# A change to a kernel

A Trainium2 kernel in raw Bass. Each change is traced through the code before it is run; then its result is given, and at the end why.

## The inputs

From the reference program:

~~~python
kernel_name = 'mk_vit_tower_postln_d1_tok_img512_r4_fbab72'
~~~

The reference program's inputs, by name, type and shape:

~~~text
x: float32 [64, 84, 84, 3]
L0_tok_conv_w: float32 [16, 16, 15, 128]
L0_tok_conv_b: float32 [128]
L0_tok_gamma: float32 [128]
L0_tok_beta: float32 [128]
L0_tok_dense_w: float32 [128, 128]
L0_tok_dense_b: float32 [128]
L0_attn_K1_w: float32 [128, 128]
L0_attn_K1_b: float32 [128]
L0_attn_Q1_w: float32 [128, 128]
L0_attn_K2_w: float32 [128, 128]
L0_attn_K2_b: float32 [128]
L0_attn_Q2_w: float32 [128, 128]
L0_attn_V_w: float32 [128, 128]
L0_attn_lambda_q1: float32 [8, 1]
L0_attn_lambda_k1: float32 [8, 1]
L0_attn_lambda_q2: float32 [8, 1]
L0_attn_lambda_k2: float32 [8, 1]
L0_attn_gn_w: float32 [128]
L0_attn_gn_b: float32 [128]
L0_attn_out_w: float32 [128, 128]
L0_attn_out_b: float32 [128]
L0_ffn_gfc1_w: float32 [128, 128]
L0_ffn_gfc1_b: float32 [128]
L0_ffn_gfc2_w: float32 [8, 128]
L0_ffn_gfc2_b: float32 [8]
L0_ffn_W1: float32 [512, 128]
L0_ffn_b1: float32 [512]
L0_ffn_W2: float32 [128, 512]
L0_ffn_b2: float32 [128]
L0_ffn_ln_g: float32 [128]
L0_ffn_ln_b: float32 [128]
L0_ffn_tv_W1: float32 [8, 512, 128]
L0_ffn_tv_b1: float32 [8, 512]
L0_ffn_tv_W2: float32 [8, 128, 512]
L0_ffn_tv_b2: float32 [8, 128]
L0_ffn_tv_ln_g: float32 [8, 128]
L0_ffn_tv_ln_b: float32 [8, 128]
~~~

## The kernel

This version passes the check below. Parts that the changes do not touch are left out, as marked.

~~~python
import concourse.bass as bass
from concourse import mybir
from contextlib import ExitStack
P = 128
NI, NS = 64, 25
NTOK = NI * NS
D, H, HD = 128, 8, 16
F, NE = 512, 8
KT = 8
NSH = 5
TM = 128
ST = 2 * TM
NSTEP = -(-NTOK // ST)
NTILE = -(-NTOK // TM)
NQ = 4
QI, QT = NI // NQ, NTOK // NQ
NG = NI // 4
NC = F // P
PAD = 8
TP = NTOK + PAD
NPS = NG // 2
NJ = 2
SJ = P // NJ
TERMS = [(0, 0), (0, 1), (0, 2), (1, 0), (1, 1), (2, 0)]
RE = NE * NJ
RB = len(TERMS) * RE
R = RB + 3 * NJ
WROW = NC * SJ * P
NU = P // RE
HE, HB = WROW // NU // 2, NJ * WROW // P // 2
HS = HE + HB
_COLS = [("dense_w", 128), ("q1", 128), ("k1", 128), ("q2", 128), ("k2", 128), ("v", 128), ("o", 128),
# ... lines 33 to 40 left out
NCONST = _at
def step_tokens(s):
    n = min(ST, NTOK - s * ST)
    return n, min(n, TM), -(-n // TM)
def build(nc, cst_d, wconv_d, xcol_d, tvw_d, sce_d, scb_d, out_d):
    f32 = mybir.dt.float32
    bf16 = mybir.dt.bfloat16
    ALU = mybir.AluOpType
    ACT = mybir.ActivationFunctionType
    AX = mybir.AxisListType
    ctx = ExitStack()
    with ctx:
        def sb(name, cols, rows=P, dt=f32):
            return ctx.enter_context(nc.sbuf_tensor(name, [rows, cols], dt))
        def sem(name):
            return ctx.enter_context(nc.semaphore(name))
# ... lines 57 to 60 left out
        stage = sb("stage", HS)
        part = [sb(f"part{i}", HS, P, bf16) for i in range(3)]
        t1 = sb("t1", NG * P)
        t2 = sb("t2", TP)
        t3 = sb("t3", TP)
        t4 = sb("t4", NG * P)
        t5 = sb("t5", NG * P)
        t6 = sb("t6", NG * P)
        PS = ctx.enter_context(nc.psum_tensor("PS", [P, 8, 512], f32))
        def C(name, rows=P):
            a, b = COL[name]
            return cst[0:rows, a:b]
        def xs(s):
            n = step_tokens(s)[0]
            return arena[:, KT * ST * s:KT * ST * s + KT * n].rearrange("p (k n) -> p k n", k=KT)
# ... lines 76 to 78 left out
        def take(n):
            at[0] += n
            assert at[0] <= 2 * NI * P
            return arena[:, at[0] - n:at[0]]
# ... lines 83 to 85 left out
        UC = 4 * 2 * 2 * NS
        E = take(4 * UC).rearrange("p (u c) -> p u c", u=4)
# ... lines 88 to 91 left out
        wm = [arena[:, i * NI * P:(i + 1) * NI * P].rearrange("p (b m) -> p b m", b=NI) for i in range(2)]
        hidv = hid[:, :].rearrange("p (c n) -> p c n", c=NC)
# ... lines 94 to 98 left out
        gtok = t5[0:R, 0:NI * 32].rearrange("p (b q) -> p b q", b=NI)
# ... lines 100 to 107 left out
        lexp = sb("lexp", 2 * H)
        neglam = sb("neglam", 2 * H)
        kb = sb("kb", 4)
        epsc = sb("epsc", 2)
        obias = sb("obias", 1)
        lnaff = sb("lnaff", 2 * D)
        st = [sb(f"st{i}", NG * 6) for i in range(4)]
        mv = [sb(f"mv{i}", NG * 2) for i in range(4)]
        sd = [sb(f"sd{i}", NG) for i in range(4)]
        rs = [sb(f"rs{i}", NG) for i in range(4)]
        w_loaded = [sem(f"w_loaded{i}") for i in range(2)]
        x_loaded = [sem(f"x_loaded{i}") for i in range(NSTEP)]
        cst_loaded = sem("cst_loaded")
        stage_loaded = [sem(f"stage_loaded{i}") for i in range(4)]
        part_done = [sem(f"part_done{i}") for i in range(3)]
        rest_done = sem("rest_done")
        scratch_written = [sem(f"scratch_written{i}") for i in range(4)]
        wrow_loaded = [sem(f"wrow_loaded{i}") for i in range(2)]
# ... lines 126 to 131 left out
        sd_done = [sem(f"sd_done{i}") for i in range(4)]
        rstd_done = [sem(f"rstd_done{i}") for i in range(4)]
        norm_done = [sem(f"norm_done{i}") for i in range(4)]
# ... lines 135 to 188 left out
        merged = [sem("merged_by_dve"), sem("merged_by_act")]
        applied = sem("applied")
        pre_done = sem("pre_done")
        htok_ready = sem("htok_ready")
        htrans_done = sem("htrans_done")
        biased = sem("biased")
        hid_ready = sem("hid_ready")
        ffn_done = sem("ffn_done")
        res_ready = sem("res_ready")
        x2b_ready = sem("x2b_ready")
        aff_part = sem("aff_part")
        aff_done = sem("aff_done")
        ident = C("ident")
        steps_for = [-(-min(NTOK, QT * (c + 1)) // ST) for c in range(NQ)]
        bank2 = [4, 5, 6, 7, 0, 1, 2, 3]
        gbank = [bank2[2 * c] for c in range(NQ)]
        def tiles(L, s):
            if L == 0:
                n, rows, nt = step_tokens(s)
                return n, rows, nt, min(2 * s + nt, NTILE)
            return ST, P, 2, 2 * s + 2
        def merged_views(m):
            cc, k = m // 8, m % 8
            b0 = 2 * (m % 2)
            src = PS[:, b0:b0 + 2, :].rearrange("p n (s j b) -> p (n s) j b", j=NJ, b=NI)
            dst = wm[cc % 2].rearrange("p b (j s) -> p s j b", j=NJ)[:, 8 * k:8 * k + 8]
            return src, dst
        def weights_free(eng, cc):
            if cc - 2 < NC:
                eng.wait_ge(pre_done, NQ * (cc - 1))
            else:
                eng.wait_ge(applied, cc - 1 - NC)
        def evac_merged(eng, m):
            src, dst = merged_views(m)
            if m % 2:
                return eng.activation(dst, src, ACT.Copy)
            return eng.tensor_copy(dst, src)
        block = ctx.enter_context(nc.Block())
        @block.sync
        def _(sp):
            half = KT // 2 * NSH * D
            sp.dma_start(w5[:, 0:half], wconv_d[:, 0:half]).then_inc(w_loaded[0], 16)
            sp.dma_start(xs(0), xcol_d[0]).then_inc(x_loaded[0], 16)
            sp.dma_start(w5[:, half:2 * half], wconv_d[:, half:2 * half]).then_inc(w_loaded[1], 16)
            sp.dma_start(cst[:, :], cst_d).then_inc(cst_loaded, 16)
            for s in range(1, NSTEP):
                sp.dma_start(xs(s), xcol_d[s]).then_inc(x_loaded[s], 16)
            sp.dma_start(stage[:, :], tvw_d[0]).then_inc(stage_loaded[0], 16)
            def store_parts(h):
                m, hv = h // 2, h % 2
                for i in range(3):
                    sp.wait_ge(part_done[i], h + 1)
                    sp.dma_start(sce_d[m, i][:, hv * HE:(hv + 1) * HE], part[i][:, 0:HE]).then_inc(scratch_written[h], 16)
                    sp.dma_start(scb_d[m, i][:, hv * HB:(hv + 1) * HB], part[i][:, HE:HS]).then_inc(scratch_written[h], 16)
                if h < 3:
                    sp.dma_start(stage[:, :], tvw_d[h + 1]).then_inc(stage_loaded[h + 1], 16)
            def load_rows(cc):
                m, c, slot = cc // NC, cc % NC, cc % 2
                if cc >= 2:
                    sp.wait_ge(merge_done, 8 * (cc - 1))
                row = 0
                for i in range(3):
                    copies = sum(t[0] == i for t in TERMS)
                    src = sce_d[m, i].rearrange("(r u) n -> r (u n)", u=NU)[:, c * SJ * P:(c + 1) * SJ * P]
                    for _ in range(copies):
                        sp.dma_start(wrow[row:row + RE, slot * SJ * P:(slot + 1) * SJ * P], src).then_inc(wrow_loaded[slot], 16)
                        row += RE
                src = scb_d[m].rearrange("i (j u) n -> (i j) (u n)", j=NJ)[:, c * SJ * P:(c + 1) * SJ * P]
                sp.dma_start(wrow[RB:R, slot * SJ * P:(slot + 1) * SJ * P], src).then_inc(wrow_loaded[slot], 16)
            for m in range(2):
                store_parts(2 * m)
                store_parts(2 * m + 1)
                if m == 0:
                    for h in range(2):
                        sp.wait_ge(scratch_written[h], 16 * 6)
                    load_rows(0)
                    load_rows(1)
            for h in range(2, 4):
                sp.wait_ge(scratch_written[h], 16 * 6)
            for cc in range(2, 2 * NC):
                load_rows(cc)
            out_v = out_d.rearrange("(g i q) d -> i q g d", i=4, q=NS)
            for s in range(0, NPS, 2):
                sp.wait_ge(norm_done[3], 2 * (s + 2))
                for i in range(4):
                    src = t5[32 * i:32 * i + NS, s * ST:(s + 2) * ST].rearrange("p (g d) -> p g d", d=D)
                    sp.dma_start(out_v[i][:, 2 * s:2 * s + 4, :], src).then_inc(stored, 16)
            sp.wait_ge(stored, 16 * 4 * (NPS // 2))
        @block.gpsimd
        def _(pool):
            pool.memset(epsc[:, 0:1], 1e-3).then_inc(eps_set, 1)
            pool.memset(epsc[:, 1:2], 1e-5).then_inc(eps_set, 1)
            pool.memset(t2[:, NTOK:NTOK + PAD], 0.0).then_inc(pads_set, 1)
            pool.memset(lamw[:, :], 1.0).then_inc(eps_set, 1)
            pool.memset(t3[:, NTOK:TP], 0.0).then_inc(pads_set, 1)
            pool.wait_ge(cst_loaded, 16)
            for w, name in enumerate(("k1_b", "k2_b")):
                for m, mask in enumerate(("even", "odd")):
                    pool.tensor_tensor(kb[:, 2 * w + m:2 * w + m + 1], C(name), C(mask), ALU.mult).then_inc(kb_ready, 1)
            pool.wait_ge(conv_done, NSTEP)
            for b in range(2):
                pool.memset(qT[b][:, NTOK:TP], 0.0).then_inc(pads_set, 1)
            pool.memset(t4[:, NTOK:TP], 0.0).then_inc(pads_set, 1)
            def split(h):
                pool.wait_ge(part_done[0], h + 1)
                pool.tensor_tensor(stage[:, :], stage[:, :], part[0][:, :], ALU.subtract).then_inc(rest_done, 1)
                pool.wait_ge(part_done[1], h + 1)
                if h >= 1:
                    pool.wait_ge(scratch_written[h - 1], 16 * 6)
                pool.tensor_tensor(part[2][:, :], stage[:, :], part[1][:, :], ALU.subtract).then_inc(part_done[2], 1)
            split(0)
            pool.wait_ge(neglam_ready, 2)
            pool.wait_ge(eps_set, 3)
            lv = lamw[:, :].rearrange("p (r g b m) -> p r g b m", r=4, g=4, b=2)
            nl = neglam[:, H:2 * H].rearrange("p (r m) -> p r m", m=2)
            for g in range(4):
                pool.tensor_copy(lv[:, :, g, 1, :], nl).then_inc(lamw_ready, 1)
            split(1)
            pool.memset(prob[:, :, :, :, :], 0.0).then_inc(probs_zeroed, 1)
            pool.wait_ge(probs_zeroed, 1)
            pool.wait_ge(lamw_ready, 4)
            for u in range(16):
                n, r = u // 4, u % 4
                c = slice(16 * r, 16 * r + 16)
                pool.wait_ge(rec_done, u + 1)
                if u >= 4:
                    pool.wait_ge(scaled, u - 3)
                pool.tensor_tensor(wr[:, c], rec[:, c], lamw[:, c], ALU.mult).then_inc(wr_done, 1)
                pool.wait_ge(wr_done, u + 1)
                ev = E[:, r, :].rearrange("p (x k) -> p x k", k=NS)
                pool.tensor_tensor(ev, ev, wr[:, c].unsqueeze(2).to_broadcast([P, 16, NS]), ALU.mult).then_inc(scaled, 1)
                pool.wait_ge(scaled, u + 1)
                if n >= 2:
                    pool.wait_ge(probT_done, n - 1)
                e4 = E[:, r, :].rearrange("p (g b m k) -> p g b m k", g=4, b=2, k=NS)
                for m in range(2):
                    pool.tensor_tensor(prob[:, n % 2, :, 2 * r + m, 0:NS], e4[:, :, 0, m, :], e4[:, :, 1, m, :],
                                       ALU.add).then_inc(prob_done, 1)
            split(2)
            split(3)
            pool.wait_ge(trans_done[1], NPS)
            pool.memset(hidv[:, :, NTOK:TP], 0.0).then_inc(pads_set, 1)
            pool.wait_ge(res_ready, NQ)
            pool.wait_ge(lnaff_ready, 1)
            v = t6[:, :].rearrange("p (t d) -> p t d", d=D)
            pool.tensor_tensor(v, v, lnaff[:, D:2 * D].unsqueeze(1).to_broadcast([P, NG, D]), ALU.add).then_inc(x2b_ready, 1)
        @block.scalar
        def _(act):
            def ln_sd(L, s, eps):
                n, rows, nt, end = tiles(L, s)
                act.wait_ge(aggr_done[L], end)
                v = mv[L][0:rows, :].rearrange("p (t x) -> p t x", x=2)[:, 2 * s:2 * s + nt, 1]
                act.activation(sd[L][0:rows, 2 * s:2 * s + nt], v, ACT.Sqrt, bias=epsc[0:rows, eps:eps + 1]).then_inc(sd_done[L], 1)
            act.wait_ge(eps_set, 2)
            def z_evac(s):
                n = step_tokens(s)[0]
                act.wait_ge(trans_done[0], s + 1)
                act.activation(t1[:, s * ST:s * ST + n], PS[:, s, 0:n], ACT.Identity, bias=C("beta"), scale=C("gamma")).then_inc(z_ready, 1)
            for s in range(NSTEP):
                ln_sd(0, s, 0)
# ... lines 349 to 354 left out
            for c in range(NQ):
                act.wait_ge(dense_done, c + 1)
                act.activation(t2[:, c * QT:(c + 1) * QT], PS[:, c, 0:QT], ACT.Identity, bias=C("dense_b")).then_inc(h_ready, 1)
            def split(h):
                act.wait_ge(stage_loaded[h], 16)
                if h >= 1:
                    act.wait_ge(scratch_written[h - 1], 16 * 6)
                act.activation(part[0][:, :], stage[:, :], ACT.Copy).then_inc(part_done[0], 1)
                act.wait_ge(rest_done, h + 1)
                act.activation(part[1][:, :], stage[:, :], ACT.Copy).then_inc(part_done[1], 1)
            act.wait_ge(kb_ready, 4)
            for c in range(NQ):
                act.wait_ge(proj_done[0], c + 1)
                act.activation(qT[0][:, c * QT:(c + 1) * QT], PS[:, 4, 0:QT], ACT.Copy).then_inc(proj_ready[0], 1)
                act.wait_ge(proj_done[3], c + 1)
                src = PS[:, 7, 0:QT].rearrange("p (b k) -> p b k", k=NS)
                for m, mask in enumerate(("even", "odd")):
                    act.activation(kX[1][:, c * QI:(c + 1) * QI, m, :], src, ACT.Identity,
                                   bias=kb[:, 2 + m:3 + m], scale=C(mask)).then_inc(proj_ready[3], 1)
            for v in (0, 2):
                act.wait_ge(v_done, v + 1)
                act.activation(vtok[:, 4 * v:4 * v + 4, :], PS[:, 4 + v, :].rearrange("p (g c) -> p g c", g=4), ACT.Copy).then_inc(v_ready[0], 1)
            split(0)
            act.wait_ge(lprod_ready, 2)
            act.activation(lexp[:, :], lprod[:, :], ACT.Exp).then_inc(lexp_ready, 1)
            def o_part(n):
                act.wait_ge(pv_done, n + 1)
                if n >= 1:
                    act.wait_ge(o_ready, 4 * n)
                src = PS[:, 4:8, 0:4 * 2 * NS].rearrange("p i (g m q) -> p i g m q", g=4, m=2)[:, :, :, 0, :]
                act.activation(otmp, src, ACT.Copy, scale=C("even")).then_inc(otmp_done, 1)
            for u in range(16):
                act.wait_ge(shifted, u + 1)
                act.activation(E[:, u % 4, :], E[:, u % 4, :], ACT.Exp, scale=HD ** -0.5).then_inc(exp_done, 1)
                if u == 2:
                    split(1)
                if u % 4 == 3 and u >= 4:
                    o_part(u // 4 - 1)
            act.wait_ge(obias_ready, 1)
            act.wait_ge(v_done, NQ)
            act.activation(t2[:, 0:NTOK], t2[:, 0:NTOK], ACT.Identity, bias=obias[:, :]).then_inc(hb_ready, 1)
            o_part(3)
            for hf in range(2):
                c = slice(hf * NTOK // 2, (hf + 1) * NTOK // 2)
                act.wait_ge(gcent_done, hf + 1)
                act.activation(t5[:, c], t4[:, c], ACT.Square).then_inc(gsq_done, 1)
            for hf in range(2):
                b = slice(hf * NI // 2, (hf + 1) * NI // 2)
                act.wait_ge(gvar_done, hf + 1)
                act.activation(gns[:, 2, b], PS[:, 2 * hf + 1, 0:NI // 2], ACT.Sqrt, bias=epsc[:, 1:2]).then_inc(gsd_done, 1)
            def x2_evac(s):
                act.wait_ge(trans_done[1], s + 1)
                src = PS[:, bank2[s], 0:ST].rearrange("p (b q) -> p b q", q=32)[:, :, 0:NS]
                act.activation(t3[:, s * 8 * NS:(s + 1) * 8 * NS].rearrange("p (b q) -> p b q", q=NS), src, ACT.Copy).then_inc(x2_ready, 1)
            for s in range(NPS):
                ln_sd(1, s, 1)
# ... lines 411 to 416 left out
            for c in range(NQ):
                act.wait_ge(gfc1_done, c + 1)
                act.activation(t5[:, c * QT:(c + 1) * QT], PS[:, gbank[c], 0:QT], ACT.Relu, bias=C("gfc1_b")).then_inc(gh_ready, 1)
            split(3)
            def htok_evac(i):
                act.wait_ge(pre_done, i + 1)
                if i >= NQ:
                    act.wait_ge(htrans_done, i - NQ + 1)
                act.activation(t1[:, (i % NQ) * 512:(i % NQ + 1) * 512], PS[:, 4 + i % 2, :], ACT.Copy).then_inc(htok_ready, 1)
            def hidden_relu(i):
                c, q = i // NQ, i % NQ
                act.wait_ge(biased, i + 1)
                v = hidv[:, c, q * QT:(q + 1) * QT]
                act.activation(v, v, ACT.Relu).then_inc(hid_ready, 1)
            for cc in range(2 * NC):
                for k in range(4):
                    m = 8 * cc + 2 * k + 1
                    act.wait_ge(merge_done, m + 1)
                    if k == 0 and cc >= 2:
                        weights_free(act, cc)
                    evac_merged(act, m).then_inc(merged[1], 1)
                if 1 <= cc <= NC:
                    for q in range(NQ + 1):
                        if q < NQ:
                            htok_evac(NQ * (cc - 1) + q)
                        if q >= 1:
                            hidden_relu(NQ * (cc - 1) + q - 1)
            for s in range(NPS):
                ln_sd(2, s, 1)
                if s >= 1:
                    ln_sd(3, s - 1, 1)
            ln_sd(3, NPS - 1, 1)
        @block.vector
        def _(dve):
            for i in range(2):
                k = slice(i * KT // 2, (i + 1) * KT // 2)
                dve.wait_ge(w_loaded[i], 16)
                v = w5.rearrange("p (k g d) -> p k d g", k=KT, g=NSH)[:, k]
                dve.tensor_reduce(weff[:, k, :], v, AX.X, ALU.add).then_inc(weff_ready, 1)
            def ln_stats(L, s, src):
                n, rows, nt, end = tiles(L, s)
                for t in range(nt):
                    i = 2 * s + t
                    dve.bn_stats(st[L][0:rows, 6 * i:6 * i + 6], src(t, rows)).then_inc(stats_done[L], 1)
                for t in range(nt):
                    i = 2 * s + t
                    dve.wait_ge(stats_done[L], i + 1)
                    dve.bn_aggr(mv[L][0:rows, 2 * i:2 * i + 2], st[L][0:rows, 6 * i:6 * i + 6]).then_inc(aggr_done[L], 1)
            def ln_norm(L, s, src, dst):
                n, rows, nt, end = tiles(L, s)
                dve.wait_ge(sd_done[L], s + 1)
                dve.reciprocal(rs[L][0:rows, 2 * s:2 * s + nt], sd[L][0:rows, 2 * s:2 * s + nt]).then_inc(rstd_done[L], 1)
                dve.wait_ge(rstd_done[L], s + 1)
                for t in range(nt):
                    i = 2 * s + t
                    dve.tensor_scalar(dst[0:rows, i * TM:(i + 1) * TM], src(t, rows), mv[L][0:rows, 2 * i:2 * i + 1],
                                      rs[L][0:rows, i:i + 1], ALU.subtract, ALU.mult).then_inc(norm_done[L], 1)
            def bank_tile(b):
                return lambda t, rows: PS[0:rows, b, t * TM:(t + 1) * TM]
# ... lines 476 to 483 left out
            for i in range(2):
                dve.tensor_tensor(lprod[:, i * H:(i + 1) * H], lam[:, 2 * i * H:(2 * i + 1) * H],
                                  lam[:, (2 * i + 1) * H:(2 * i + 2) * H], ALU.mult).then_inc(lprod_ready, 1)
            dve.wait_ge(small_done, 1)
            dve.tensor_scalar(obias[:, :], PS[:, 7, 0:1], C("out_b"), None, ALU.add).then_inc(obias_ready, 1)
            dve.tensor_copy(lnaff[:, :], PS[:, 7, 128:128 + 2 * D]).then_inc(lnaff_ready, 1)
            dve.wait_ge(kb_ready, 4)
            for c in range(NQ):
# ... lines 492 to 505 left out
            def soft_shift(u):
                n, r = u // 4, u % 4
                c = slice(16 * r, 16 * r + 16)
                src = PS[:, r, 0:UC].rearrange("p (x k) -> p x k", k=NS)
                dve.wait_ge(scores_done, u + 1)
                dve.tensor_reduce(mx[:, c], src, AX.X, ALU.max).then_inc(max_done, 1)
                dve.wait_ge(max_done, u + 1)
                if n >= 1:
                    dve.wait_ge(prob_done, 2 * (u - 3))
                dve.tensor_tensor(E[:, r, :].rearrange("p (x k) -> p x k", k=NS), src,
                                  mx[:, c].unsqueeze(2).to_broadcast([P, 16, NS]), ALU.subtract).then_inc(shifted, 1)
            def soft_sum(u):
                r = u % 4
                c = slice(16 * r, 16 * r + 16)
                dve.wait_ge(exp_done, u + 1)
                dve.tensor_reduce(sm[:, c], E[:, r, :].rearrange("p (x k) -> p x k", k=NS), AX.X, ALU.add).then_inc(sum_done, 1)
                dve.wait_ge(sum_done, u + 1)
                if u >= 4:
                    dve.wait_ge(wr_done, u - 3)
                dve.reciprocal(rec[:, c], sm[:, c]).then_inc(rec_done, 1)
            def prob_transpose(n):
                dve.wait_ge(prob_done, 8 * (n + 1))
                if n >= 2:
                    dve.wait_ge(pv_done, n - 1)
                dve.transpose(probT[:, n % 2].rearrange("p g h q -> p (g h q)"),
                              prob[:, n % 2].rearrange("p g h k -> p (g h k)")).then_inc(probT_done, 1)
            oT = t1[:, 0:NTOK].rearrange("p (n g i q) -> p n i g q", n=NQ, g=4, i=4)
            def o_sum(n):
                dve.wait_ge(otmp_done, n + 1)
                for i in range(4):
                    src = PS[:, 4 + i, 0:4 * 2 * NS].rearrange("p (g m q) -> p g m q", g=4, m=2)[:, :, 1, :]
                    dve.scalar_tensor_tensor(out=oT[:, n, i], in0=src, scalar=C("odd"), in1=otmp[:, i],
                                             op0=ALU.mult, op1=ALU.add).then_inc(o_ready, 1)
# ... lines 539 to 548 left out
            HT, HI = NTOK // 2, NI // 2
# ... lines 550 to 565 left out
            for hf in range(2):
                b = slice(hf * HI, (hf + 1) * HI)
                dve.wait_ge(gsd_done, hf + 1)
                dve.reciprocal(gns[:, 3, b], gns[:, 2, b]).then_inc(grstd_done, 1)
                dve.wait_ge(grstd_done, hf + 1)
                v = t4[:, hf * HT:(hf + 1) * HT].rearrange("p (b k) -> p b k", k=NS)
                dve.scalar_tensor_tensor(out=v, in0=v, scalar=C("gn_w"), in1=gns[:, 3, b].unsqueeze(2).to_broadcast([P, HI, NS]),
                                         op0=ALU.mult, op1=ALU.mult).then_inc(xn_ready, 1)
            for s in range(NPS + 1):
                if s < NPS:
# ... lines 576 to 579 left out
            for c in range(NQ):
                dve.wait_ge(gh_ready, c + 1)
                dve.tensor_reduce(ghsum[:, c * QI:(c + 1) * QI], t5[:, c * QT:(c + 1) * QT].rearrange("p (b k) -> p b k", k=NS),
                                  AX.X, ALU.add).then_inc(ghsum_done, 1)
            dve.wait_ge(gfc2_done, 1)
            dve.tensor_scalar(gate1, PS[0:R, 5, 0:NI], 1.0 / NS, C("gate_b", R), ALU.mult, ALU.add).then_inc(gate1_done, 1)
            dve.wait_ge(gate1_done, 1)
            dve.tensor_copy(gpart[0][:, :], gate1).then_inc(gsplit, 1)
            dve.wait_ge(gsplit, 1)
            dve.tensor_tensor(grest, gate1, gpart[0][:, :], ALU.subtract).then_inc(gsplit, 1)
            dve.wait_ge(gsplit, 2)
            dve.tensor_copy(gpart[1][:, :], grest).then_inc(gsplit, 1)
            dve.wait_ge(gsplit, 3)
            dve.tensor_tensor(gpart[2][:, :], grest, gpart[1][:, :], ALU.subtract).then_inc(gsplit, 1)
            dve.tensor_scalar(gsel, gpart[0][:, :], C("gpart", R)[:, 0:1], None, ALU.mult).then_inc(gsplit, 1)
            for i in (1, 2):
                dve.wait_ge(gsplit, 4 + i)
                dve.scalar_tensor_tensor(out=gsel, in0=gpart[i][:, :], scalar=C("gpart", R)[:, i:i + 1], in1=gsel,
                                         op0=ALU.mult, op1=ALU.add).then_inc(gsplit, 1)
            dve.wait_ge(gsplit, 7)
            for j in range(NJ):
                dve.tensor_scalar(gates[:, j * NI:(j + 1) * NI], gsel, C("slice", R)[:, j:j + 1], None, ALU.mult).then_inc(gates_ready, 1)
            dve.wait_ge(b1_done, 1)
            dve.tensor_copy(b1m, PS[:, 7, 0:NC * NI].rearrange("p (c b) -> p c b", c=NC)).then_inc(b1_ready, 1)
            dve.wait_ge(b1_ready, 1)
            dve.tensor_copy(gtok, gate1.unsqueeze(2).to_broadcast([R, NI, 32])).then_inc(gtok_done, 1)
            def hidden_bias(i):
                c, q = i // NQ, i % NQ
                dve.wait_ge(htrans_done, i + 1)
                dve.tensor_tensor(hidv[:, c, q * QT:(q + 1) * QT].rearrange("p (b k) -> p b k", k=NS),
                                  PS[:, 6 + i % 2, :].rearrange("p (b k) -> p b k", k=32)[:, :, 0:NS],
                                  b1m[:, c, q * QI:(q + 1) * QI].unsqueeze(2).to_broadcast([P, QI, NS]), ALU.add).then_inc(biased, 1)
            for cc in range(2 * NC):
                for k in range(4):
                    m = 8 * cc + 2 * k
                    dve.wait_ge(merge_done, m + 1)
                    if k == 0 and cc >= 2:
                        weights_free(dve, cc)
                    evac_merged(dve, m).then_inc(merged[0], 1)
                if 1 <= cc <= NC:
                    for q in range(NQ):
                        hidden_bias(NQ * (cc - 1) + q)
            for q in range(NQ):
                dve.wait_ge(ffn_done, q + 1)
                dve.tensor_tensor(t4[:, q * 512:(q + 1) * 512], PS[:, 4 + q, :], t6[:, q * 512:(q + 1) * 512], ALU.add).then_inc(res_ready, 1)
            def affine(s):
                v = t4[:, s * ST:(s + 1) * ST]
                v3 = v.rearrange("p (t d) -> p t d", d=D)
                dve.wait_ge(norm_done[2], 2 * (s + 1))
                dve.tensor_tensor(v3, v3, lnaff[:, 0:D].unsqueeze(1).to_broadcast([P, 2, D]), ALU.mult).then_inc(aff_part, 1)
                dve.wait_ge(aff_part, s + 1)
                if s == 0:
                    dve.wait_ge(x2b_ready, 1)
                dve.tensor_tensor(v, v, t6[:, s * ST:(s + 1) * ST], ALU.add).then_inc(aff_done, 1)
            def t4_tile(s):
                return lambda t, rows: t4[0:rows, s * ST + t * TM:s * ST + (t + 1) * TM]
            for s in range(NPS + 2):
                if s < NPS:
                    dve.wait_ge(res_ready, s // 2 + 1)
                    ln_stats(2, s, t4_tile(s))
                if 1 <= s <= NPS:
                    ln_norm(2, s - 1, t4_tile(s - 1), t4)
                    affine(s - 1)
                    dve.wait_ge(aff_done, s)
                    ln_stats(3, s - 1, t4_tile(s - 1))
                if s >= 2:
                    ln_norm(3, s - 2, t4_tile(s - 2), t5)
        @block.tensor
        def _(pe):
            def transposes(L, s, bank, src):
                n, rows, nt, end = tiles(L, s)
                pe.wait_ge(norm_done[L], end)
                for t in range(nt):
                    i = 2 * s + t
                    mm = pe.transpose(PS[:, bank, t * TM:t * TM + rows], src[0:rows, i * TM:(i + 1) * TM], ident[0:rows, 0:rows])
                mm.then_inc(trans_done[L], 1)
            def conv(s):
                n, rows, nt = step_tokens(s)
                pe.wait_ge(x_loaded[s], 16)
                for t in range(nt):
                    for k in range(KT):
                        if s == 0 and t == 0 and k % (KT // 2) == 0:
                            pe.wait_ge(weff_ready, k // (KT // 2) + 1)
                        mm = pe.matmul(PS[0:rows, s, t * TM:(t + 1) * TM], xs(s)[:, k, t * TM:t * TM + rows], weff[:, k, :],
                                       start=(k == 0), stop=(k == KT - 1))
                mm.then_inc(conv_done, 1)
            for s in range(NSTEP):
                conv(s)
# ... lines 668 to 674 left out
            pe.matmul(PS[:, 7, 128:256], C("coef", NE + 1), C("ln_g", NE + 1), start=True, stop=True)
            pe.matmul(PS[:, 7, 256:384], C("coef", NE + 1), C("ln_b", NE + 1), start=True, stop=True).then_inc(small_done, 1)
            for c in range(NQ):
                pe.wait_ge(z_ready, steps_for[c])
                pe.matmul(PS[:, c, 0:QT], C("dense_w"), t1[:, c * QT:(c + 1) * QT], start=True, stop=True).then_inc(dense_done, 1)
            pe.wait_ge(z_ready, NSTEP)
            pe.wait_ge(obias_ready, 1)
            pe.wait_ge(lnaff_ready, 1)
            for c in range(NQ):
                pe.wait_ge(h_ready, c + 1)
                for w, name in enumerate(("q1", "k1", "q2", "k2")):
                    if c >= 1:
                        pe.wait_ge(proj_ready[w], (2 if w in (1, 3) else 1) * c)
                    pe.matmul(PS[:, 4 + w, 0:QT], C(name), t2[:, c * QT:(c + 1) * QT], start=True, stop=True).then_inc(proj_done[w], 1)
            pe.wait_ge(pads_set, 1)
            for v in range(4):
# ... lines 691 to 709 left out
            def values(n):
                pe.wait_ge(probT_done, n + 1)
                if n >= 1:
                    pe.wait_ge(o_ready, 4 * n)
                for i in range(4):
                    for g in range(4):
                        for r in range(4):
                            mm = pe.matmul(PS[32 * r:32 * r + 32, 4 + i, g * 2 * NS:(g + 1) * 2 * NS],
                                           vtok[32 * i:32 * i + 32, 4 * n + g, 32 * r:32 * r + 32],
                                           probT[32 * i:32 * i + 32, n % 2, g, 2 * r:2 * r + 2, 0:NS], start=True, stop=True)
                mm.then_inc(pv_done, 1)
            pe.wait_ge(pads_set, 5)
            pe.wait_ge(v_ready[0], 2)
# ... lines 723 to 729 left out
            HI = NI // 2
            for hf in range(2):
                pe.wait_ge(gsum_done, hf + 1)
                pe.matmul(PS[:, 2 * hf, 0:HI], C("gnsum"), gns[:, 0, hf * HI:(hf + 1) * HI], start=True, stop=True).then_inc(gmean_done, 1)
            for hf in range(2):
                pe.wait_ge(gsqsum_done, hf + 1)
                pe.matmul(PS[:, 2 * hf + 1, 0:HI], C("gnsum"), gns[:, 1, hf * HI:(hf + 1) * HI], start=True, stop=True).then_inc(gvar_done, 1)
            pe.wait_ge(hb_ready, 1)
            for s in range(NPS):
# ... lines 739 to 742 left out
                for g in range(2):
                    for i in range(4):
# ... lines 745 to 747 left out
                        mm = pe.matmul(o, t2[:, c:c + 32], ident, start=False, stop=True)
                mm.then_inc(attn_done, 1)
                if s >= 2:
                    transposes(1, s - 2, bank2[s - 2], t6)
            transposes(1, NPS - 2, bank2[NPS - 2], t6)
            transposes(1, NPS - 1, bank2[NPS - 1], t6)
            for c in range(NQ):
                pe.wait_ge(x2_ready, 2 * c + 2)
                pe.matmul(PS[:, gbank[c], 0:QT], C("gfc1"), t3[:, c * QT:(c + 1) * QT], start=True, stop=True).then_inc(gfc1_done, 1)
            pe.wait_ge(ghsum_done, NQ)
            pe.matmul(PS[0:R, 5, 0:NI], C("gfc2"), ghsum, start=True, stop=True).then_inc(gfc2_done, 1)
            pe.wait_ge(gate1_done, 1)
            for c in range(NC):
                mm = pe.matmul(PS[:, 7, c * NI:(c + 1) * NI], C("tvb1", R)[:, c * P:(c + 1) * P], gate1, start=True, stop=True)
            mm.then_inc(b1_done, 1)
            pe.wait_ge(gates_ready, NJ)
            def merge(cc):
                w = wrow[:, (cc % 2) * SJ * P:(cc % 2 + 1) * SJ * P].rearrange("p (s m) -> p s m", m=P)
                pe.wait_ge(wrow_loaded[cc % 2], 16 * (len(TERMS) + 1) * (cc // 2 + 1))
                for m in range(8 * cc, 8 * cc + 8):
                    if m >= 2:
                        pe.wait_ge(merged[m % 2], m // 2)
                    for i in range(8):
                        mm = pe.matmul(PS[:, 2 * (m % 2) + i // 4, (i % 4) * P:(i % 4 + 1) * P], w[:, 8 * (m % 8) + i, :], gates[:, :],
                                       start=True, stop=True)
                    mm.then_inc(merge_done, 1)
            def hidden_transpose(i):
                pe.wait_ge(htok_ready, i + 1)
                if i >= 2:
                    pe.wait_ge(biased, i - 1)
                for g in range(4):
                    c = (i % NQ) * 512 + g * P
                    mm = pe.transpose(PS[:, 6 + i % 2, g * P:(g + 1) * P], t1[:, c:c + P], ident)
                mm.then_inc(htrans_done, 1)
            def apply1(c):
                pe.wait_ge(merged[0], 4 * (c + 1))
                pe.wait_ge(merged[1], 4 * (c + 1))
                for q in range(NQ):
                    i = NQ * c + q
                    if i >= 2:
                        pe.wait_ge(htok_ready, i - 1)
                    for b in range(QI):
                        im = q * QI + b
                        mm = pe.matmul(PS[32 * (b % 4):32 * (b % 4) + 32, 4 + i % 2, (b // 4) * P:(b // 4 + 1) * P],
                                       t3[:, im * NS:im * NS + 32], wm[c % 2][:, im, :], start=True, stop=True)
                    mm.then_inc(pre_done, 1)
                    if q >= 1:
                        hidden_transpose(i - 1)
                hidden_transpose(NQ * c + NQ - 1)
            def apply2(c):
                pe.wait_ge(merged[0], 4 * (NC + c + 1))
                pe.wait_ge(merged[1], 4 * (NC + c + 1))
                if c == 0:
                    pe.wait_ge(hid_ready, NQ * NC)
                    pe.wait_ge(pads_set, 6)
                    pe.wait_ge(gtok_done, 1)
                for q in range(NQ):
                    if c == 0:
                        for g in range(4):
                            im = q * QI + 4 * g
                            pe.matmul(PS[:, 4 + q, g * D:(g + 1) * D], gtok[:, im:im + 4, :].rearrange("p b q -> p (b q)"),
                                      C("tvb2", R), start=(g == 0), stop=False, skip_group_check=True)
                    for b in range(QI):
                        im = q * QI + b
                        mm = pe.matmul(PS[32 * (b % 4):32 * (b % 4) + 32, 4 + q, (b // 4) * D:(b // 4 + 1) * D],
                                       hidv[:, c, im * NS:im * NS + 32], wm[c % 2][:, im, :],
                                       start=False, stop=(c == NC - 1), skip_group_check=True)
                    if c == NC - 1:
                        mm.then_inc(ffn_done, 1)
                if c < NC - 1:
                    mm.then_inc(applied, 1)
            def apply(cc):
                apply1(cc) if cc < NC else apply2(cc - NC)
            merge(0)
            for cc in range(1, 2 * NC):
                merge(cc)
                apply(cc - 1)
            apply(2 * NC - 1)
def _layout(np, i):
    f4 = np.float32
    a = {k: np.asarray(v) for k, v in i.items()}
    x = a["x"]
    xp = np.zeros((NI, x.shape[1] + 1, x.shape[2] + 1, 3), f4)
    xp[:, 1:, 1:] = x
# ... lines 832 to 853 left out
    def put(name, v):
        lo, hi = COL[name]
        v = v.reshape(v.shape[0], -1)
        assert v.shape[1] == hi - lo, name
        cst[0:v.shape[0], lo:hi] = v
# ... lines 859 to 862 left out
    def rows(tv, base, first_only):
        v = np.zeros((R, base.size), f4)
        for t in range(len(TERMS)):
            for e in range(NE):
                for j in range(NJ):
                    if not first_only or (t, j) == (0, 0):
                        v[t * RE + e * NJ + j] = tv[e]
        for k in range(3 * NJ):
            if not first_only or k == 0:
                v[RB + k] = base
        return v
# ... lines 874 to 887 left out
    put("slice", np.tile(np.eye(NJ, dtype=f4), (R // NJ, 1)))
# ... lines 889 to 899 left out
    def halves(tv, base):
        tv = tv.reshape(P, 2, HE)
        base = base.reshape(P, 2, HB)
        return [np.concatenate([tv[:, h], base[:, h]], 1) for h in range(2)]
    def w1(v):
        return v.reshape(-1, NC, NJ, SJ, D).transpose(0, 2, 1, 3, 4)
    def w2(v):
        return v.reshape(-1, NJ, SJ, NC, P).transpose(0, 1, 3, 2, 4)
# ... lines 908 to 912 left out
def kernel(**inputs):
# ... lines 914 to 920 left out
    d = {n: nc.dram_tensor(n, v.shape, f32, kind="ExternalInput").ap() for n, v in arrays.items()}
    out = nc.dram_tensor("out", (NTOK, D), f32, kind="ExternalOutput").ap()
# ... lines 923 to 925 left out
    sce = nc.dram_tensor("parts_tv", (2, 3, P, 2 * HE), bf16, kind="Internal").ap()
    scb = nc.dram_tensor("parts_base", (2, 3, P, 2 * HB), bf16, kind="Internal").ap()
# ... lines 928 to 931 left out
~~~

## The check

Each version is built for the chip and then run in the instruction-level simulator with its race detector on. The run must end, and the outputs must be finite and agree with the reference within bounds. A version can fail by a data race, a semaphore race, a deadlock, NaN or inf, wrong values, a read of memory that it has not written, or a refusal by the build. The simulator fills memory that was never written with NaN and refuses most reads of bytes that still belong to an earlier tile.

## Change 1, to the kernel above

~~~diff
--- before.py
+++ after.py
@@ -111,6 +111,7 @@
         epsc = sb("epsc", 2)
         obias = sb("obias", 1)
         lnaff = sb("lnaff", 2 * D)
+        nms = sb("nms", NG)
         st = [sb(f"st{i}", NG * 6) for i in range(4)]
         mv = [sb(f"mv{i}", NG * 2) for i in range(4)]
         sd = [sb(f"sd{i}", NG) for i in range(4)]
@@ -196,6 +197,7 @@
         ffn_done = sem("ffn_done")
         res_ready = sem("res_ready")
         x2b_ready = sem("x2b_ready")
+        shift_done = sem("shift_done")
         aff_part = sem("aff_part")
         aff_done = sem("aff_done")
         ident = C("ident")
@@ -303,7 +305,6 @@
             nl = neglam[:, H:2 * H].rearrange("p (r m) -> p r m", m=2)
             for g in range(4):
                 pool.tensor_copy(lv[:, :, g, 1, :], nl).then_inc(lamw_ready, 1)
-            split(1)
             pool.memset(prob[:, :, :, :, :], 0.0).then_inc(probs_zeroed, 1)
             pool.wait_ge(probs_zeroed, 1)
             pool.wait_ge(lamw_ready, 4)
@@ -324,14 +325,15 @@
                 for m in range(2):
                     pool.tensor_tensor(prob[:, n % 2, :, 2 * r + m, 0:NS], e4[:, :, 0, m, :], e4[:, :, 1, m, :],
                                        ALU.add).then_inc(prob_done, 1)
+            split(1)
             split(2)
             split(3)
             pool.wait_ge(trans_done[1], NPS)
             pool.memset(hidv[:, :, NTOK:TP], 0.0).then_inc(pads_set, 1)
-            pool.wait_ge(res_ready, NQ)
+            pool.wait_ge(htrans_done, NQ * NC)
             pool.wait_ge(lnaff_ready, 1)
-            v = t6[:, :].rearrange("p (t d) -> p t d", d=D)
-            pool.tensor_tensor(v, v, lnaff[:, D:2 * D].unsqueeze(1).to_broadcast([P, NG, D]), ALU.add).then_inc(x2b_ready, 1)
+            pool.tensor_tensor(t1[:, :].rearrange("p (t d) -> p t d", d=D), t6[:, :].rearrange("p (t d) -> p t d", d=D),
+                               lnaff[:, D:2 * D].unsqueeze(1).to_broadcast([P, NG, D]), ALU.add).then_inc(x2b_ready, 1)
         @block.scalar
         def _(act):
             def ln_sd(L, s, eps):
@@ -362,8 +364,13 @@
                 act.activation(part[0][:, :], stage[:, :], ACT.Copy).then_inc(part_done[0], 1)
                 act.wait_ge(rest_done, h + 1)
                 act.activation(part[1][:, :], stage[:, :], ACT.Copy).then_inc(part_done[1], 1)
+            act.wait_ge(stage_loaded[0], 16)
+            act.activation(part[0][:, :], stage[:, :], ACT.Copy).then_inc(part_done[0], 1)
             act.wait_ge(kb_ready, 4)
             for c in range(NQ):
+                if c == 2:
+                    act.wait_ge(rest_done, 1)
+                    act.activation(part[1][:, :], stage[:, :], ACT.Copy).then_inc(part_done[1], 1)
                 act.wait_ge(proj_done[0], c + 1)
                 act.activation(qT[0][:, c * QT:(c + 1) * QT], PS[:, 4, 0:QT], ACT.Copy).then_inc(proj_ready[0], 1)
                 act.wait_ge(proj_done[3], c + 1)
@@ -374,7 +381,6 @@
             for v in (0, 2):
                 act.wait_ge(v_done, v + 1)
                 act.activation(vtok[:, 4 * v:4 * v + 4, :], PS[:, 4 + v, :].rearrange("p (g c) -> p g c", g=4), ACT.Copy).then_inc(v_ready[0], 1)
-            split(0)
             act.wait_ge(lprod_ready, 2)
             act.activation(lexp[:, :], lprod[:, :], ACT.Exp).then_inc(lexp_ready, 1)
             def o_part(n):
@@ -386,14 +392,13 @@
             for u in range(16):
                 act.wait_ge(shifted, u + 1)
                 act.activation(E[:, u % 4, :], E[:, u % 4, :], ACT.Exp, scale=HD ** -0.5).then_inc(exp_done, 1)
-                if u == 2:
-                    split(1)
                 if u % 4 == 3 and u >= 4:
                     o_part(u // 4 - 1)
             act.wait_ge(obias_ready, 1)
             act.wait_ge(v_done, NQ)
             act.activation(t2[:, 0:NTOK], t2[:, 0:NTOK], ACT.Identity, bias=obias[:, :]).then_inc(hb_ready, 1)
             o_part(3)
+            split(1)
             for hf in range(2):
                 c = slice(hf * NTOK // 2, (hf + 1) * NTOK // 2)
                 act.wait_ge(gcent_done, hf + 1)
@@ -429,23 +434,32 @@
                 v = hidv[:, c, q * QT:(q + 1) * QT]
                 act.activation(v, v, ACT.Relu).then_inc(hid_ready, 1)
             for cc in range(2 * NC):
-                for k in range(4):
-                    m = 8 * cc + 2 * k + 1
+                for q in range(NQ):
+                    m = 8 * cc + 2 * q + 1
                     act.wait_ge(merge_done, m + 1)
-                    if k == 0 and cc >= 2:
+                    if q == 0 and cc >= 2:
                         weights_free(act, cc)
                     evac_merged(act, m).then_inc(merged[1], 1)
-                if 1 <= cc <= NC:
-                    for q in range(NQ + 1):
-                        if q < NQ:
-                            htok_evac(NQ * (cc - 1) + q)
-                        if q >= 1:
-                            hidden_relu(NQ * (cc - 1) + q - 1)
+                    i = NQ * (cc - 1) + q
+                    if 2 <= i < NQ * NC + 2:
+                        hidden_relu(i - 2)
+                    if 0 <= i < NQ * NC:
+                        htok_evac(i)
+            def final_norm(s):
+                act.wait_ge(shift_done, s + 1)
+                for t in range(2):
+                    i = 2 * s + t
+                    c = slice(i * TM, (i + 1) * TM)
+                    act.activation(t5[:, c], t4[:, c], ACT.Identity, bias=nms[:, i:i + 1], scale=rs[3][:, i:i + 1]).then_inc(norm_done[3], 1)
             for s in range(NPS):
                 ln_sd(2, s, 1)
                 if s >= 1:
                     ln_sd(3, s - 1, 1)
+                if s >= 2:
+                    final_norm(s - 2)
             ln_sd(3, NPS - 1, 1)
+            final_norm(NPS - 2)
+            final_norm(NPS - 1)
         @block.vector
         def _(dve):
             for i in range(2):
@@ -610,27 +624,42 @@
                                   PS[:, 6 + i % 2, :].rearrange("p (b k) -> p b k", k=32)[:, :, 0:NS],
                                   b1m[:, c, q * QI:(q + 1) * QI].unsqueeze(2).to_broadcast([P, QI, NS]), ALU.add).then_inc(biased, 1)
             for cc in range(2 * NC):
-                for k in range(4):
-                    m = 8 * cc + 2 * k
+                for q in range(NQ):
+                    m = 8 * cc + 2 * q
                     dve.wait_ge(merge_done, m + 1)
-                    if k == 0 and cc >= 2:
+                    if q == 0 and cc >= 2:
                         weights_free(dve, cc)
                     evac_merged(dve, m).then_inc(merged[0], 1)
-                if 1 <= cc <= NC:
-                    for q in range(NQ):
-                        hidden_bias(NQ * (cc - 1) + q)
+                    i = NQ * (cc - 1) + q
+                    if 2 <= i < NQ * NC + 2:
+                        hidden_bias(i - 2)
             for q in range(NQ):
                 dve.wait_ge(ffn_done, q + 1)
                 dve.tensor_tensor(t4[:, q * 512:(q + 1) * 512], PS[:, 4 + q, :], t6[:, q * 512:(q + 1) * 512], ALU.add).then_inc(res_ready, 1)
+            def ln_rstd(L, s):
+                dve.wait_ge(sd_done[L], s + 1)
+                dve.reciprocal(rs[L][:, 2 * s:2 * s + 2], sd[L][:, 2 * s:2 * s + 2]).then_inc(rstd_done[L], 1)
+                dve.wait_ge(rstd_done[L], s + 1)
             def affine(s):
-                v = t4[:, s * ST:(s + 1) * ST]
-                v3 = v.rearrange("p (t d) -> p t d", d=D)
-                dve.wait_ge(norm_done[2], 2 * (s + 1))
-                dve.tensor_tensor(v3, v3, lnaff[:, 0:D].unsqueeze(1).to_broadcast([P, 2, D]), ALU.mult).then_inc(aff_part, 1)
-                dve.wait_ge(aff_part, s + 1)
+                for t in range(2):
+                    i = 2 * s + t
+                    v = t4[:, i * TM:(i + 1) * TM]
+                    dve.scalar_tensor_tensor(out=v, in0=v, scalar=mv[2][:, 2 * i:2 * i + 1], in1=lnaff[:, 0:D],
+                                             op0=ALU.subtract, op1=ALU.mult).then_inc(aff_part, 1)
+                ln_rstd(2, s)
                 if s == 0:
                     dve.wait_ge(x2b_ready, 1)
-                dve.tensor_tensor(v, v, t6[:, s * ST:(s + 1) * ST], ALU.add).then_inc(aff_done, 1)
+                for t in range(2):
+                    i = 2 * s + t
+                    v = t4[:, i * TM:(i + 1) * TM]
+                    dve.wait_ge(aff_part, i + 1)
+                    dve.scalar_tensor_tensor(out=v, in0=v, scalar=rs[2][:, i:i + 1], in1=t1[:, i * TM:(i + 1) * TM],
+                                             op0=ALU.mult, op1=ALU.add).then_inc(aff_done, 1)
+            def final_shift(s):
+                ln_rstd(3, s)
+                m = mv[3][:, :].rearrange("p (t x) -> p t x", x=2)[:, 2 * s:2 * s + 2, 0]
+                dve.scalar_tensor_tensor(out=nms[:, 2 * s:2 * s + 2], in0=m, scalar=-1.0, in1=rs[3][:, 2 * s:2 * s + 2],
+                                         op0=ALU.mult, op1=ALU.mult).then_inc(shift_done, 1)
             def t4_tile(s):
                 return lambda t, rows: t4[0:rows, s * ST + t * TM:s * ST + (t + 1) * TM]
             for s in range(NPS + 2):
@@ -638,12 +667,11 @@
                     dve.wait_ge(res_ready, s // 2 + 1)
                     ln_stats(2, s, t4_tile(s))
                 if 1 <= s <= NPS:
-                    ln_norm(2, s - 1, t4_tile(s - 1), t4)
                     affine(s - 1)
-                    dve.wait_ge(aff_done, s)
+                    dve.wait_ge(aff_done, 2 * s)
                     ln_stats(3, s - 1, t4_tile(s - 1))
                 if s >= 2:
-                    ln_norm(3, s - 2, t4_tile(s - 2), t5)
+                    final_shift(s - 2)
         @block.tensor
         def _(pe):
             def transposes(L, s, bank, src):
@@ -761,10 +789,11 @@
                 mm = pe.matmul(PS[:, 7, c * NI:(c + 1) * NI], C("tvb1", R)[:, c * P:(c + 1) * P], gate1, start=True, stop=True)
             mm.then_inc(b1_done, 1)
             pe.wait_ge(gates_ready, NJ)
-            def merge(cc):
+            def merge(cc, q):
                 w = wrow[:, (cc % 2) * SJ * P:(cc % 2 + 1) * SJ * P].rearrange("p (s m) -> p s m", m=P)
-                pe.wait_ge(wrow_loaded[cc % 2], 16 * (len(TERMS) + 1) * (cc // 2 + 1))
-                for m in range(8 * cc, 8 * cc + 8):
+                if q == 0:
+                    pe.wait_ge(wrow_loaded[cc % 2], 16 * (len(TERMS) + 1) * (cc // 2 + 1))
+                for m in range(8 * cc + 2 * q, 8 * cc + 2 * q + 2):
                     if m >= 2:
                         pe.wait_ge(merged[m % 2], m // 2)
                     for i in range(8):
@@ -779,50 +808,49 @@
                     c = (i % NQ) * 512 + g * P
                     mm = pe.transpose(PS[:, 6 + i % 2, g * P:(g + 1) * P], t1[:, c:c + P], ident)
                 mm.then_inc(htrans_done, 1)
-            def apply1(c):
-                pe.wait_ge(merged[0], 4 * (c + 1))
-                pe.wait_ge(merged[1], 4 * (c + 1))
-                for q in range(NQ):
-                    i = NQ * c + q
-                    if i >= 2:
-                        pe.wait_ge(htok_ready, i - 1)
-                    for b in range(QI):
-                        im = q * QI + b
-                        mm = pe.matmul(PS[32 * (b % 4):32 * (b % 4) + 32, 4 + i % 2, (b // 4) * P:(b // 4 + 1) * P],
-                                       t3[:, im * NS:im * NS + 32], wm[c % 2][:, im, :], start=True, stop=True)
-                    mm.then_inc(pre_done, 1)
-                    if q >= 1:
-                        hidden_transpose(i - 1)
-                hidden_transpose(NQ * c + NQ - 1)
-            def apply2(c):
-                pe.wait_ge(merged[0], 4 * (NC + c + 1))
-                pe.wait_ge(merged[1], 4 * (NC + c + 1))
-                if c == 0:
+            def apply1(c, q):
+                i = NQ * c + q
+                if i >= 2:
+                    pe.wait_ge(htok_ready, i - 1)
+                for b in range(QI):
+                    im = q * QI + b
+                    mm = pe.matmul(PS[32 * (b % 4):32 * (b % 4) + 32, 4 + i % 2, (b // 4) * P:(b // 4 + 1) * P],
+                                   t3[:, im * NS:im * NS + 32], wm[c % 2][:, im, :], start=True, stop=True)
+                mm.then_inc(pre_done, 1)
+                if i >= 1:
+                    hidden_transpose(i - 1)
+                if i == NQ * NC - 1:
+                    hidden_transpose(i)
+            def apply2(c, q):
+                if c == 0 and q == 0:
                     pe.wait_ge(hid_ready, NQ * NC)
                     pe.wait_ge(pads_set, 6)
                     pe.wait_ge(gtok_done, 1)
+                if c == 0:
+                    for g in range(4):
+                        im = q * QI + 4 * g
+                        pe.matmul(PS[:, 4 + q, g * D:(g + 1) * D], gtok[:, im:im + 4, :].rearrange("p b q -> p (b q)"),
+                                  C("tvb2", R), start=(g == 0), stop=False, skip_group_check=True)
+                for b in range(QI):
+                    im = q * QI + b
+                    mm = pe.matmul(PS[32 * (b % 4):32 * (b % 4) + 32, 4 + q, (b // 4) * D:(b // 4 + 1) * D],
+                                   hidv[:, c, im * NS:im * NS + 32], wm[c % 2][:, im, :],
+                                   start=False, stop=(c == NC - 1), skip_group_check=True)
+                if c == NC - 1:
+                    mm.then_inc(ffn_done, 1)
+                elif q == NQ - 1:
+                    mm.then_inc(applied, 1)
+            for cc in range(2 * NC + 1):
+                if cc >= 1:
+                    pe.wait_ge(merged[0], 4 * cc)
+                    pe.wait_ge(merged[1], 4 * cc)
                 for q in range(NQ):
-                    if c == 0:
-                        for g in range(4):
-                            im = q * QI + 4 * g
-                            pe.matmul(PS[:, 4 + q, g * D:(g + 1) * D], gtok[:, im:im + 4, :].rearrange("p b q -> p (b q)"),
-                                      C("tvb2", R), start=(g == 0), stop=False, skip_group_check=True)
-                    for b in range(QI):
-                        im = q * QI + b
-                        mm = pe.matmul(PS[32 * (b % 4):32 * (b % 4) + 32, 4 + q, (b // 4) * D:(b // 4 + 1) * D],
-                                       hidv[:, c, im * NS:im * NS + 32], wm[c % 2][:, im, :],
-                                       start=False, stop=(c == NC - 1), skip_group_check=True)
-                    if c == NC - 1:
-                        mm.then_inc(ffn_done, 1)
-                if c < NC - 1:
-                    mm.then_inc(applied, 1)
-            def apply(cc):
-                apply1(cc) if cc < NC else apply2(cc - NC)
-            merge(0)
-            for cc in range(1, 2 * NC):
-                merge(cc)
-                apply(cc - 1)
-            apply(2 * NC - 1)
+                    if cc < 2 * NC:
+                        merge(cc, q)
+                    if 1 <= cc <= NC:
+                        apply1(cc - 1, q)
+                    elif cc > NC:
+                        apply2(cc - 1 - NC, q)
 def _layout(np, i):
     f4 = np.float32
     a = {k: np.asarray(v) for k, v in i.items()}
~~~

### Trace

1. The diff in order.
- Adds `nms` (NG = 16 columns) and semaphore `shift_done`.
- Pool: `split(1)` moves behind the 16-trip softmax loop. The last add now writes `t1` from `t6` and `lnaff` after `htrans_done` 16.
- Act: `split(0)` is unrolled, with its second half at `c == 2`. `split(1)` moves after `o_part(3)`.
- Act chunk loop: each q evacuates one odd merge, then runs `hidden_relu(i - 2)`, then `htok_evac(i)`. New `final_norm` writes `t5` and increments `norm_done[3]`.
- DVE chunk loop: the same, with even merges and `hidden_bias(i - 2)`. `affine` is rewritten over `aff_part`/`aff_done`. `final_shift` replaces `ln_norm(3)`.
- PE: `merge`, `apply1` and `apply2` are cut per q, in one loop over cc = 0..8. Banks are 0..3 for merges and 4..7 for the rest.

2. Unrolled `split(0)`. Act writes `part[0]` after `stage_loaded[0]`. Pool subtracts after `part_done[0]` 1 and increments `rest_done`. Act waits `rest_done` 1 at c = 2. Does Pool need something later from Act first? Before its `split(0)`, Pool waits only on `cst_loaded` and `conv_done` 7. It closes there.

3. `split(1)`. Act waits `stage_loaded[1]`, issued by SP once all three `part_done` reach 1, and `scratch_written[0]` 96. Pool reaches its half after u = 15, which needs `rec_done` 16 and therefore `exp_done` 16, all before Act's `split(1)`. The order 0, 1, 2, 3 holds on both queues. `prob` is now cleared earlier. Its placement is in lines left out, though it appears to be a carve of the arena, and Pool has already waited `conv_done` 7.

4. Pool's `t1` write. Readers of `t1` in this phase are the hidden transposes. `htrans_done` 16 = NQ * NC covers all of them, and every `htok_evac` write precedes its transpose. `t6` was finished before `trans_done[1]` 8. DVE waits `x2b_ready` before its first read of `t1`.

5. `affine` reads `mv[2]` before `ln_rstd` waits `sd_done[2]`. Is that a same-engine read too early? For `affine(0)` in trip 1, `ln_stats(2, 1)` waits `stats_done[2]` 3, raised by a `bn_stats` issued after `bn_aggr` 1. For `affine(7)` no `ln_stats(2, 8)` exists, but `affine(6)` waited `rstd_done[2]` 7, raised by a reciprocal issued after `bn_aggr` 15. The Trainium skill (VectorE: DVE Perf Modes) says a same-engine read-after-write needs a semaphore or an intervening DVE op; both are present. The arithmetic is (x - mean) * gain * rstd + (x2 + bias), as before.

6. Final norm. `final_shift` gives nms = mean * -1 * rstd, and Act computes t4 * rstd + nms after `shift_done` s + 1. `norm_done[3]` reaches 16 and SP waits 4, 8, 12, 16. In trip s DVE needs `sd_done[3]` s - 1, made by Act in trip s - 1, so the two queues advance together.

7. Interleaved loop, early trips. At cc = 1, q = 0 (i = 0), PE merges m = 8, 9, then runs `apply1(0, 0)`; Act evacuates m = 9 and then token block 0. At i = 1, `hidden_transpose(0)` waits `htok_ready` 1, from Act's previous trip. No circular wait there.

8. Middle trip, cc = 2, q = 2 (i = 6). PE merges m = 20, 21 after `merged` 10 on each parity. `apply1` waits `htok_ready` 5 (block 4, same bank 4). `hidden_transpose(5)` waits `htok_ready` 6 and `biased` 4. `biased` 4 is `hidden_bias(3)`, in DVE trip i = 5, and it needs `htrans_done` 4, from PE trip i = 4. This advances. `weights_free` at cc = 2 wants `pre_done` 4, supplied during cc = 1.

9. End of the first matrix, cc = 4, q = 3 (i = 15). PE runs transposes 14 and 15. Act's trip 15 does `hidden_relu(13)` and `htok_evac(15)`, so `htok_ready` reaches 16 and transpose 15 can go. After this trip `hid_ready` is 14; reluing of blocks 14 and 15 is deferred.

10. Where do blocks 14 and 15 land? The condition `2 <= i < NQ * NC + 2` with i = 4 * (cc - 1) + q admits i = 16 and 17, that is cc = 5 with q = 0 and q = 1. Each comes behind that trip's `act.wait_ge(merge_done, m + 1)`.
- cc = 5, q = 0: m = 41, wait `merge_done` 42, then `hidden_relu(14)`, `hid_ready` 15.
- cc = 5, q = 1: m = 43, wait `merge_done` 44, then `hidden_relu(15)`, `hid_ready` 16.

11. PE at cc = 5. With q = 0, `merge(5, 0)` runs m = 40 and 41, bringing `merge_done` to 42. Since cc > NC, `apply2(0, 0)` follows, and `if c == 0 and q == 0:` executes `pe.wait_ge(hid_ready, NQ * NC)`, which is 16. The merge of m = 42, 43 belongs to q = 1, behind this wait on the same queue.

12. Can `hid_ready` reach 16 another way? Its only increment is in `hidden_relu`, once per block. Block 15 needs Act past `merge_done` 44, and also `biased` 16. DVE's `hidden_bias(15)` sits in its cc = 5, q = 1 trip, behind `merge_done` 43 for m = 42. `merge_done` has one producer, `merge` on PE, and stands at 42. PE waits for Act, and Act and DVE wait for PE. In the old order PE ran all eight merges of chunk 5 before `apply2(0)`, so nothing blocked; that order is gone.

13. Remaining places. The leading waits at cc = 5, `merged` 20 on both parities, are met by chunk 4's evacuations. Merge banks 0..3 stay apart from banks 4..7, and each reuse has its wait. `nms` is 64 bytes per partition. No new operand breaks an engine rule: Pool's new add uses SBUF only.

14. Weighing. The cycle among `hid_ready` 16, `merge_done` 43/44 and `biased` 16 does not depend on timing, and no race stands before it in the printed lines. The forecast is that the run stops with PE on `hid_ready` at the start of the second matrix's application.

Verdict before the run: it deadlocks (chance of passing: 2 in 100).

### Result

The version deadlocked.

~~~text
DeadlockException: Deadlock detected!
simulate(): machine quiescent with 13 timeline(s) still parked — deadlock:
  Core 0: ACT waits for PE, PE waits for ACT.
  Core 0: ACT is stuck at I-671 (Activation, kernel.py:226): merge_done (Sem210) is 42 and must be >= 44. PE I-3535 (Matmult, kernel.py:800) would add 1, but comes 28 instructions after I-3506, where PE is stuck; 21 more instructions would add to it.
  Core 0: PE is stuck at I-3506 (EventSemaphore, just before kernel.py:832): hid_ready (Sem218) is 15 and must be >= 16. ACT I-673 (Activation, kernel.py:435) would add 1, but comes 1 instruction after I-671, where ACT is stuck.
  Core 0: PL is stuck at I-3999 (EventSe
~~~

## Trying a fix

Steps 11 and 12 found it: PE stands at `hid_ready` 15 of 16, ACT at `merge_done` 42 of 44, its `hidden_relu(15)` just behind. The Pool line is cut. Each q should ask only for what ACT can supply before the next merges: 14, 15, then 16 before banks 6 and 7.

~~~diff
--- before.py
+++ after.py
@@ -823,6 +823,7 @@
                     hidden_transpose(i)
             def apply2(c, q):
+                if c == 0:
+                    pe.wait_ge(hid_ready, min(NQ * NC, NQ * NC - 2 + q))
                 if c == 0 and q == 0:
-                    pe.wait_ge(hid_ready, NQ * NC)
                     pe.wait_ge(pads_set, 6)
                     pe.wait_ge(gtok_done, 1)
~~~

`apply2(0, q)` reads only hidden chunk 0, whose four blocks lie well below count 14. Banks 4 and 5 are free after `htok_ready` 16; `hid_ready` 16 at q = 2 covers the last `hidden_bias` reads of banks 6 and 7. Counts 15 and 16 need only merges already issued. The risk is a hidden race in the rewritten final norm, which the first run never reached; its printed waits recount well, so passing is likely. Chance of passing: 87 in 100.

The patched version passed the check.

The run confirms that the cycle is gone and that nothing behind it fails, the new final norm included; the patched version was not run on a chip. The patch cures the fault and gives up no part of the change. The counts 14 and 15 at q = 0 and 1 ask for more than the reads of hidden chunk 0 need, yet less than the wait they replace. The code shows no second place to mend.

## Why change 1 failed

The deciding rule is in the code: on its own queue, each engine's wait must come before an increment only if the awaited count can be made without that increment. Before the change Act relued blocks 14 and 15 in its `cc` = 4 trip, ahead of its waits on chunk 5, and PE issued all eight merges of chunk 5 ahead of `apply2(0)`, so one wait for all blocks was safe. The change deferred those two blocks behind merges of chunk 5 and also put the merges of q = 1 behind the wait. The Trainium skill (Debugging Trainium Hangs) names unsatisfiable semaphore waits as a cause of hangs, so a chip would hang too; not run there.

The trace in hindsight. The forecast was right, and steps 10 to 12 decided it. The message confirms the Act and PE ends; the printed part does not show the DVE end, which follows from the code.

Step 3 rests on left-out lines where it says `prob` "appears to be a carve of the arena", and where it says that the order 0, 1, 2, 3 holds on both queues: the call of `split(2)` on Act is not printed. The patched version keeps the moved splits, the `t1` write, `affine` and `final_norm`, which settles the doubts of steps 2 to 6 for this checker only.

To carry over. When engine loops are interleaved more finely, recheck the drain of the pipeline: for the last deferred block, list the waits ahead of its increment on every engine in the chain, and see whether their producer stands behind a wait for that same block.
